# A change to a kernel

A Trainium2 kernel in raw Bass. Each change is traced through the code before it is run; then its result is given, and at the end why.

## The inputs

From the reference program:

~~~python
kernel_name = 'mk_xattn_ffn_d2_seqx_r4_b75a77'
~~~

The reference program's inputs, by name, type and shape:

~~~text
x: float32 [16, 256, 256]
ctx_1024: float32 [16, 256, 256]
L0_ffn_gate_w: float32 [256, 8]
L0_ffn_gate_b: float32 [8]
L0_ffn_w1: float32 [8, 256, 1024]
L0_ffn_b1: float32 [8, 1024]
L0_ffn_w2: float32 [8, 1024, 256]
L0_ffn_b2: float32 [8, 256]
L1_xattn_w_q: float32 [256, 256]
L1_xattn_w_kv: float32 [512, 256]
L1_xattn_w_out: float32 [256, 256]
L1_xattn_b_out: float32 [256]
L1_ffn_w1: float32 [1024, 256]
L1_ffn_b1: float32 [1024]
L1_ffn_w2: float32 [256, 1024]
L1_ffn_b2: float32 [256]
~~~

## The kernel

This version passes the check below. Parts that the changes do not touch are left out, as marked.

~~~python
from contextlib import ExitStack
import concourse.bass as bass
from concourse import mybir
F32 = mybir.dt.float32
F32R = mybir.dt.float32r
F16 = mybir.dt.float16
FP8 = mybir.dt.float8e4
I32 = mybir.dt.int32
U32 = mybir.dt.uint32
ACT = mybir.ActivationFunctionType
ALU = mybir.AluOpType
AX = mybir.AxisListType
P = 128
BATCHES, SEQ, DIM = 16, 256, 256
HEADS = 16
DH = DIM // HEADS
EXPERTS, HID, TOP = 8, 1024, 2
TOKENS = BATCHES * SEQ
TILES = TOKENS // P
QT = SEQ // P
KC = DIM // P
FC = HID // P
PAIRS = HEADS // 2
STACK = 64
SHIFT = 3 * DH
GROUPS = HEADS // 4
VW = 32
ST = 2
SLOT_ROWS = ST * P
SLOT_TILES = TOKENS * TOP // SLOT_ROWS + EXPERTS - 1
# ... lines 31 to 36 stand in the diff
EPS = 1e-5
SCALE = DH ** -0.5
def wait(eng, sem, value):
    if isinstance(value, int) and value <= 0:
        return
    eng.wait_ge(sem, value)
def alone(eng):
    eng.nop(nofuse=True)
class Step:
    def __init__(self, t, n, u, t0):
        self.t, self.n, self.u, self.t0 = t, n, u, t0
    def shift(self, k):
# ... lines 49 to 63 left out
        self.at = {use: (n % banks, n // banks) for n, use in enumerate(uses)}
# ... lines 65 to 67 left out
def has(b):
    return 0 <= b < BATCHES
def first_attention(nc, const, dram, weights, raw, kvT, ctx_in, ctx_loaded):
    FIRST, END = -5, BATCHES + 2
    PARTS = 3 * 16
    MAX_ROW = STACK - 1
# ... lines 74 to 83 left out
    with ExitStack() as ctx:
        def sb(name, shape, dt=F32):
            return ctx.enter_context(nc.sbuf_tensor(f"{name}_0", shape, dt))
        def sem(name):
            return ctx.enter_context(nc.semaphore(f"{name}_0"))
# ... lines 89 to 122 left out
        ln_step, rstd_ready, normed_ready = sem("ln_step"), sem("rstd_ready"), sem("normed_ready")
        ln2_step, rstd2_ready, norm2_ready = sem("ln2_step"), sem("rstd2_ready"), sem("norm2_ready")
        recip_done, y_ready = sem("recip_done"), sem("y_ready")
        stored, norm2_stored = several(2, sem, "stored"), several(2, sem, "norm2_stored")
# ... lines 127 to 132 stand in the diff
            bank, turn = spares.place(use)
            wait(eng, freed[bank], turn)
            return bank
        def full_spare(eng, use):
# ... lines 137 to 159 left out
        def _(sp):
            def load_x(a):
                wait(sp, normed_ready, (a - 1) * QT)
                if a >= 8:
                    sp.wait_ge(y_ready, (a - 7) * QT)
# ... lines 165 to 173 left out
            def stack(dst, cut, blocks, done):
                for j, part in enumerate(blocks):
                    sp.dma_start(dst[j:P:4, :, :], cut[:, part, :, :].bitcast(F32)).then_inc(done, 16)
# ... lines 177 to 186 left out
            def stack_neg(m):
                read_spare(sp, ("negT", m))
                for par in range(2):
                    at = STACK * par + MAX_ROW
                    sp.dma_start(q_stack[m % 4][at:at + 1, :, :], neg_rows[m % 2][PAIRS * par:PAIRS * (par + 1), :, :]
                                 ).then_inc(neg_stacked[m % 2], 16)
            def body(b):
# ... lines 194 to 204 left out
                if has(b + 1):
                    stack_neg(b + 1)
                if has(b + 3):
                    stack_q(b + 3)
# ... lines 209 to 222 stand in the diff
            for u in range(2):
                sp.wait_ge(stored[u], BATCHES // 2 * 16)
                sp.wait_ge(norm2_stored[u], BATCHES // 2 * 16)
        @block.gpsimd
        def _(pool):
            def split_k(a):
# ... lines 229 to 234 left out
                nc.gpsimd.tensor_tensor(k_cut[a % 2][:, 1], k_in[a % 2][:], k_cut[a % 2][:, 0].bitcast(F32),
                                        ALU.subtract).then_inc(k_cut_step, 1)
# ... lines 237 to 239 left out
            def apply(src, dst, rs, mv, rs_ready, done, t):
                pool.wait_ge(rs_ready, t + 1)
                for q in range(QT):
                    nc.gpsimd.tensor_scalar(dst(q), src(q), mv[:, q, 0:1], rs[:, q:q + 1],
                                            ALU.subtract, ALU.mult).then_inc(done, 1)
            def residual(d):
# ... lines 246 to 248 left out
                for q in range(QT):
                    read_spare(pool, (("out", q), d))
                    nc.gpsimd.tensor_tensor(y_out[d % 2][:, q, :], att[d % 2][:, q, :], x_in[d % 8][:, q, :],
                                            ALU.add).then_inc(y_ready, 1)
# ... lines 253 to 268 stand in the diff
            def weights_lo(w, n):
                pool.wait_ge(w_hi, n + 1)
                nc.gpsimd.tensor_tensor(w[1][:], raw[:], w[0][:].bitcast(F32), ALU.subtract).then_inc(w_lo, 1)
# ... lines 272 to 280 stand in the diff
                if has(b + 4):
                    power(var_eps, rstd, ln_step, rstd_ready, b + 4)
                if has(b + 4) and b + 4 >= RAMP:
                    full_spare(pool, ("qT", b + 2))
# ... lines 285 to 409 left out
        def _(act):
            act.dma_start(gate_w[:], dram["gate_w"].rearrange("(c p) e -> p c e", p=P)).then_inc(const_loaded, 16)
            act.dma_start(gate_b[:], dram["gate_b"].partition_broadcast(P)).then_inc(const_loaded, 16)
            def clear_k(u):
                nc.scalar.activation(k_stack[u][:].bitcast(F32R), const["max_rows"][:].unsqueeze(2).to_broadcast([P, PAIRS, SEQ]),
                                     ACT.Copy).then_inc(k_zeroed, 1)
            def k_hi_out(a):
# ... lines 417 to 420 left out
                nc.scalar.activation(k_cut[a % 2][:, 0], k_in[a % 2][:], ACT.Copy).then_inc(k_cut_step, 1)
# ... lines 422 to 426 left out
            def pv_out(b, gg):
# ... lines 428 to 430 left out
                nc.scalar.activation(outT[b % 2][:, gg, :], spare[bank][:, 0:SEQ], ACT.Copy).then_inc(freed[bank], 1)
            def neg_out(m):
# ... lines 433 to 435 left out
                nc.scalar.activation(neg_rows[m % 2][:, 0, :], spare[bank][0:HEADS, 0:SEQ], ACT.Copy).then_inc(freed[bank], 1)
            def q_hi_out(a):
# ... lines 438 to 440 left out
                nc.scalar.activation(q_cut[a % 2][:, 0], spare[bank][:].rearrange("p (c n) -> p c n", c=KC), ACT.Copy).then_inc(q_hi, 1)
            def norm2_out(f):
# ... lines 443 to 445 left out
                nc.scalar.activation(norm2T[:], spare[bank][:], ACT.Copy).then_inc(freed[bank], 1)
            def body(b):
                if has(b + 4) and b + 4 < 4:
# ... lines 449 to 460 stand in the diff
                    if g == 0:
                        if has(b - 1):
                            pv_out(b - 1, 3)
# ... lines 464 to 477 left out
        def _(dve):
# ... lines 479 to 484 left out
            def ln_stats(src, s6, step):
                for q in range(QT):
                    nc.vector.bn_stats(s6[:, q, :], src[:, q, :]).then_inc(step, 1)
            def ln_var(s6, mv, veps, step, done, t):
                wait(dve, done, t * QT)
                dve.wait_ge(step, t * LN_STEPS + QT)
                alone(dve)
                for q in range(QT):
                    nc.vector.bn_aggr(mv[:, q, :], s6[:, q, :]).then_inc(step, 1)
                dve.wait_ge(step, t * LN_STEPS + 2 * QT)
                nc.vector.tensor_scalar(veps[:], mv[:, :, 1], EPS, None, ALU.add).then_inc(step, 1)
# ... lines 496 to 564 left out
def second_attention(nc, const, dram, weights):
    FIRST, END = -6, BATCHES + 2
    PARTS = 3 * 16
    MAX_ROW = STACK - 1
# ... lines 569 to 581 left out
    with ExitStack() as ctx:
        def sb(name, shape, dt=F32):
            return ctx.enter_context(nc.sbuf_tensor(f"{name}_1", shape, dt))
        def sem(name):
            return ctx.enter_context(nc.semaphore(f"{name}_1"))
# ... lines 587 to 618 left out
        gathered, scaled, x2_step, biased = several(2, sem, "gathered"), sem("scaled"), sem("x2_step"), sem("biased")
# ... lines 620 to 649 left out
        def _(sp):
# ... lines 651 to 676 left out
            def stack_neg(m):
                read_spare(sp, ("negT", m))
                for par in range(2):
                    at = STACK * par + MAX_ROW
# ... lines 681 to 1077 left out
def constants(nc, const):
    with ExitStack() as ctx:
        made = ctx.enter_context(nc.semaphore("const_made"))
        block = ctx.enter_context(nc.Block())
        @block.gpsimd
        def _(pool):
            nc.gpsimd.memset(const["ident"][:], 0.0).then_inc(made, 1)
            nc.gpsimd.memset(const["neg_half"][:], -0.5).then_inc(made, 1)
            nc.gpsimd.iota(const["rank"][:], pattern=[[-1, EXPERTS]], base=EXPERTS, channel_multiplier=0,
                           allow_small_or_imprecise_dtypes=True).then_inc(made, 1)
            nc.gpsimd.iota(const["slot_tile"][:], pattern=[[SLOT_ROWS, SLOT_TILES]], base=0, channel_multiplier=0,
                           allow_small_or_imprecise_dtypes=True).then_inc(made, 1)
            pool.wait_ge(made, 4)
            nc.gpsimd.affine_select(out=const["ident"][:], in_=const["ident"][:], compare_op=ALU.not_equal, fill=1.0,
                                    base=0, pattern=[[-1, P]], channel_multiplier=1).then_inc(made, 1)
            pool.wait_ge(made, 5)
            nc.gpsimd.tensor_copy(const["ident_r"][:], const["ident"][:]).then_inc(made, 1)
            nc.gpsimd.tensor_tensor(const["max_rows"][:], const["ident"][:, STACK - 1:STACK], const["ident"][:, P - 1:P], ALU.add).then_inc(made, 1)
            pool.wait_ge(made, 7)
def load_expert(eng, dram, expert_w, e, place, loaded):
    eng.dma_start(expert_w["w1"][:, :, place, :], dram["e_w1"][e].rearrange("(c p) f -> p c f", p=P)).then_inc(loaded, 16)
    eng.dma_start(expert_w["w2"][1][:, :, place, :].bitcast(F32), dram["e_w2"][e].rearrange("(c p) d -> p c d", p=P)).then_inc(loaded, 16)
LOADS = 2 * 16
# ... lines 1101 to 1104 left out
def gather_rows(pool, const, dram, n, rows, done):
    for q in range(ST):
        j = n * ST + q
        pool.indirect_dma_start(out=rows[:, q, :], out_offset=None, in_=dram["norm2"],
                                in_offset=bass.IndirectOffsetOnAxis(ap=const["token"][:, j:j + 1], axis=0)).then_inc(done, 16)
def store_rows(pool, dram, n, staging, gathered, staged):
    pool.wait_ge(gathered[n % 2], (staged_before(n) + 1) * ST * 16)
    wait(pool, staged[n % 2], staged_before(n) * 16)
    pool.dma_start(dram["slots_in"][n * SLOT_ROWS:(n + 1) * SLOT_ROWS, :].rearrange("(q p) d -> p q d", p=P),
                   staging[n % STAGES][:]).then_inc(staged[n % 2], 16)
def gather_tiles(pool, const, dram, tiles, staging, gathered, staged):
    for n in tiles:
        wait(pool, staged[n % 2], (staged_before(n - STAGES) + 1) * 16 if n > STAGES else 0)
        gather_rows(pool, const, dram, n, staging[n % STAGES], gathered[n % 2])
# ... lines 1119 to 1125 stand in the diff
        def sem(name):
            return ctx.enter_context(nc.semaphore(name))
        TE = [P, TILES, EXPERTS]
# ... lines 1129 to 1139 stand in the diff
        counts = [sb(f"counts{k}", [P, PAD + TILES, EXPERTS], F32R) for k in range(3)]
        ends = [sb(f"ends{k}", [P, EPAD + EXPERTS]) for k in range(3)]
        rounded, base = sb("rounded", [P, EXPERTS]), sb("base", [P, EXPERTS])
        in_expert = sb("in_expert", TE)
        slot_f, row_f, block_f = [sb(name, [P, TOP, TILES]) for name in ("slot_f", "row_f", "block_f")]
        gap, ratio, denom = sb("gap", [P, TILES]), sb("ratio", [P, TILES]), sb("denom", [P, TILES])
        passed = sb("passed", [P, SLOT_TILES, EXPERTS - 1])
        expert_f, place_f, over_f = [sb(n, [P, SLOT_TILES]) for n in ("expert_f", "place_f", "over_f")]
        c_cut = [sb(f"ctx_cut{u}", [P, 2, KC, SEQ], F32R) for u in range(CUTS)]
        k_out = [sb(f"k_out{u}", [P, KC, SEQ]) for u in range(OUTS)]
        v_out = [sb(f"v_out{u}", [P, QT, HEADS, VW]) for u in range(OUTS)]
        w2 = expert_w["w2"]
# ... lines 1152 to 1224 stand in the diff
                    k = 0
                    for c in range(KC):
                        for w, a in ((0, 0), (0, 1), (1, 0)):
                            last = nc.tensor.matmul(k_ps[b % 2][:, c_out, :], kvT[w][:, c, c_out * P:(c_out + 1) * P],
                                                    c_cut[b % CUTS][:, a, c, :], start=(k == 0), stop=(k == 3 * KC - 1))
                            k += 1
                last.then_inc(kv_filled, 1)
                if has(b - 2):
                    pe.wait_ge(kv_ready, 2 * (b - 2) + 2)
                for q in range(QT):
                    k = 0
                    for c in range(KC):
                        for a, w in ((0, 0), (0, 1), (1, 0)):
                            last = nc.tensor.matmul(v_ps[b % 2][:, q, :], c_cut[b % CUTS][:, a, c, q * P:(q + 1) * P],
                                                    kvT[w][:, c, DIM:2 * DIM], start=(k == 0), stop=(k == 3 * KC - 1))
                            k += 1
# ... lines 1241 to 1251 stand in the diff
                for j in range(GROUP):
                    last = nc.tensor.matmul(table_ps[:, 0:BLOCKS], is_row[g % ROWS][:, j, :], block_token[g % ROWS][:, j, :],
                                            start=(g == 0 and j == 0), stop=(g == GROUPS_OF_ROWS - 1 and j == GROUP - 1))
                last.then_inc(rows_used, 1)
# ... lines 1256 to 1262 left out
        def _(dve):
            n_step = 0
            def link(instruction):
                nonlocal n_step
                n_step += 1
                instruction.then_inc(step, 1)
                dve.wait_ge(step, n_step)
            V = nc.vector
# ... lines 1271 to 1277 left out
            for s in range(TOP):
                link(V.tensor_reduce(best[s][:], left, AX.X, ALU.max))
                link(V.tensor_tensor(mark[:], left, over_experts(best[s][:]), ALU.is_equal))
                link(V.tensor_tensor(mark[:], mark[:], rank_b, ALU.mult))
                link(V.tensor_reduce(first_of[:], mark[:], AX.X, ALU.max))
                link(V.tensor_tensor(onehot[:, s], rank_b, over_experts(first_of[:]), ALU.is_equal))
# ... lines 1284 to 1305 stand in the diff
            while shift < EXPERTS:
                dst = 1 if src != 1 else 2
                link(V.tensor_tensor(ends[dst][:, EPAD:], ends[src][:, EPAD:], ends[src][:, EPAD - shift:EPAD + EXPERTS - shift], ALU.add))
                src, shift = dst, 2 * shift
# ... lines 1310 to 1321 left out
            per_group = TILES // GROUP
            for g in range(GROUPS_OF_ROWS):
                s, tiles = g // per_group, slice(g % per_group * GROUP, (g % per_group + 1) * GROUP)
                def over(ap, n):
# ... lines 1326 to 1337 stand in the diff
            link(V.tensor_reduce(expert_f[:], passed[:], AX.X, ALU.add))
            dve.wait_ge(rows_used, GROUPS_OF_ROWS)
            V.tensor_copy(const["token"][:], table_ps[:, 0:BLOCKS]).then_inc(token_ready, 1)
            link(V.tensor_copy(const["expert"][:], expert_f[:]))
# ... lines 1342 to 1345 left out
            link(V.tensor_scalar(const["ends"][:], end, 1.0 / SLOT_ROWS, None, ALU.mult))
            link(V.tensor_copy(const["slot"][:], slot_f[:]))
            dve.wait_ge(w_hi, 1)
            V.tensor_tensor(w2[1][:, :, 0, :], w2[1][:, :, 0, :].bitcast(F32), w2[0][:, :, 0, :].bitcast(F32),
                            ALU.subtract).then_inc(weights_ready, 1)
            for c in range(KC):
                dve.wait_ge(w1_hi, c + 1)
                V.tensor_tensor(first_tile["w1"][1][:, c, :], expert_w["w1"][:, c, 0, :], first_tile["w1"][0][:, c, :].bitcast(F32),
                                ALU.subtract).then_inc(w1_ready, 1)
            dve.wait_ge(ratio_ready, 1)
            link(V.tensor_scalar(denom[:], ratio[:], 1.0, None, ALU.add))
            link(V.reciprocal(const["route_w"][:, 0, :], denom[:]))
# ... lines 1358 to 1386 stand in the diff
        def sem(name):
            return ctx.enter_context(nc.semaphore(name))
        def two(make, name, *a):
            return [make(f"{name}{u}", *a) for u in range(2)]
# ... lines 1391 to 1395 left out
        w1 = [[first_tile["w1"][k], sb(f"tile_w1_{s}1", [P, KC, HID], F32R)] for k, s in enumerate(("hi", "lo"))]
# ... lines 1397 to 1407 left out
        y_filled, y_ready = sem("y_filled"), sem("slot_y_ready")
        expert_loaded, w_hi = sem("expert_loaded"), sem("expert_hi")
# ... lines 1410 to 1412 left out
        def has(t):
            return not isinstance(t, int) or 0 <= t < SLOT_TILES
# ... lines 1415 to 1429 left out
        def _(sp):
            def body(b):
                n = b.shift(1)
                if has(n.t) and n.t0 > 0:
                    e = sp.value_load(const["expert"][0:1, bass.ds(n.t, 1)], min_val=0, max_val=EXPERTS - 1)
                    sp.wait_ge(weights_ready, e + 1)
                    alone(sp)
                    wait(sp, xT_filled, n.t - 1)
                    alone(sp)
# ... lines 1439 to 1458 stand in the diff
                nc.gpsimd.tensor_tensor(w2[1][:, :, place, :], w2[1][:, :, place, :].bitcast(F32),
# ... lines 1460 to 1469 stand in the diff
                if e < 6:
                    gather_tiles(pool, const, dram, range(tiles_at[e - 1], tiles_at[e]), staging, gathered, staged)
                load(e)
                split(e)
        @block.tensor
        def _(pe):
            places = OfTiles(pe, "place", PLACES)
            def turn_x(n):
                if n.t0 == 0:
                    pe.wait_ge(first_tile["gathered"], ST * 16)
# ... lines 1480 to 1501 left out
            def down(o):
                place = places.of(o)
                wait(pe, y_ready, o.t - 1)
# ... lines 1505 to 1559 left out
                nc.vector.tensor_tensor(w1[1][n.u][:, c, :], of_place(expert_w["w1"], c, places.of(n)),
                                        w1[0][n.u][:, c, :].bitcast(F32), ALU.subtract).then_inc(w1_ready, 1)
# ... lines 1562 to 1595 left out
def feed_forward(nc, const, dram, weights):
# ... lines 1597 to 1599 left out
    with ExitStack() as ctx:
        def sb(name, shape, dt=F32):
            return ctx.enter_context(nc.sbuf_tensor(name, shape, dt))
        def sem(name):
            return ctx.enter_context(nc.semaphore(name))
# ... lines 1605 to 1623 left out
        y_filled, y_ready, out_ready = sem("f_y_filled"), sem("f_y_ready"), sem("f_out_ready")
        first, loop_first, loop_end, end = -1, 2, CHUNKS - 2, CHUNKS + 1
        block = ctx.enter_context(nc.Block())
        def has(t):
            return not isinstance(t, int) or 0 <= t < CHUNKS
# ... lines 1629 to 1658 left out
        def _(pe):
# ... lines 1660 to 1679 left out
            def down(b, q):
# ... lines 1681 to 1687 left out
                    last = nc.tensor.matmul(y_ps[q][:, 0:DIM], h8[b.u][:, f, q * P:(q + 1) * P], weights["w2T"][:, f, :],
                                            start=(f == 0), stop=(f == FC - 1))
# ... lines 1690 to 1702 left out
        def _(act):
            def body(b):
                n = b.shift(1)
                if has(b.t):
                    wait(act, y_filled, (b.t - 1) * CT)
                    for f in range(FC):
                        act.wait_ge(h_filled, b.t * FC + f + 1)
                        alone(act)
                        nc.scalar.activation(h8[b.u][:, f, :], h_ps[f % 2][:], ACT.Relu, bias=weights["b1T"][:, f:f + 1],
                                             saturate=False).then_inc(h_ready, 1)
# ... lines 1713 to 1719 left out
        def _(dve):
# ... lines 1721 to 1744 left out
            def body(b):
# ... lines 1746 to 1750 left out
                if has(b.t):
                    wait(dve, out_ready, (b.t - 1) * CT)
                    for q in range(CT):
                        dve.wait_ge(y_filled, b.t * CT + q + 1)
                        nc.vector.tensor_tensor(out16[b.u][:, q, :], y_ps[q][:, 0:DIM], b2_16[:], ALU.add).then_inc(y_ready, 1)
            run_bodies(dve, body, first, loop_first, loop_end, end)
def build(nc, dram, phases=5):
    with ExitStack() as ctx:
        def sb(name, shape, dt=F32):
            return ctx.enter_context(nc.sbuf_tensor(name, shape, dt))
        const = {
            "ident": sb("ident", [P, P]), "ident_r": sb("ident_r", [P, P], F32R),
            "neg_half": sb("neg_half", [P, 4]), "max_rows": sb("max_rows", [P, 1]),
            "rank": sb("rank", [P, EXPERTS]), "slot_tile": sb("slot_tile", [P, SLOT_TILES]),
            "logits": sb("all_logits", [P, TILES, EXPERTS]),
            "route_w": sb("route_w", [P, TOP, TILES]), "slot": sb("slot", [P, TOP, TILES], U32),
            "token": sb("token_of_slot", [P, BLOCKS], U32),
            "expert": sb("expert_of_tile", [P, SLOT_TILES], I32), "place": sb("place_of_tile", [P, SLOT_TILES], I32),
            "ends": sb("ends_of_experts", [P, EXPERTS], I32),
        }
        weights = {
            "qoT": [sb(f"qoT_{s}", [P, KC, 2 * DIM], F32R) for s in ("hi", "lo")],
            "w2T": sb("w2T", [P, FC, DIM], FP8), "b1T": sb("f_b1T", [P, FC]),
        }
        constants(nc, const)
        with ExitStack() as moe:
            def mb(name, shape, dt=F32):
                return moe.enter_context(nc.sbuf_tensor(name, shape, dt))
            def sem(name):
# ... lines 1780 to 1786 stand in the diff
            raw, ctx_own = mb("raw", [P, KC, 2 * DIM]), [mb(f"ctx_in{u}", [P, KC, SEQ]) for u in range(CTX - 2)]
            ctx_in = [t[:] for t in ctx_own] + [raw[:, u, :].rearrange("p (c n) -> p c n", c=KC) for u in range(2)]
            ctx_loaded = [sem(f"ctx_loaded{u}") for u in range(CTX)]
            first_attention(nc, const, dram, weights, raw, kvT, ctx_in, ctx_loaded)
            if phases < 2:
                return
            expert_w = {
                "w1": mb("e_w1", [P, KC, PLACES, HID]),
# ... lines 1795 to 1811 stand in the diff
        second_attention(nc, const, dram, weights)
        if phases < 5:
            return
        feed_forward(nc, const, dram, weights)
# ... lines 1816 to 1821 left out
def program(nc, shapes, phases=5):
    dram = {}
    for name, short in NAMES.items():
        ap = nc.dram_tensor(f"in_{name}", shapes[name], F32, kind="ExternalInput").ap()
        dram[short] = ap.rearrange("b s d -> (b s) d") if short in ("x", "ctx") else ap
    dram["out"] = nc.dram_tensor("out", (BATCHES, SEQ, DIM), F32, kind="ExternalOutput").ap().rearrange("b s d -> (b s) d")
    for name, rows in (("x1", TOKENS), ("norm2", TOKENS), ("slots_in", SLOTS), ("slots_out", SLOTS), ("x3", TOKENS)):
        dram[name] = nc.dram_tensor(name, (rows, DIM), F32, kind="Internal").ap()
    dram["k_compact"] = nc.dram_tensor("in_k_compact", (BATCHES, P, KC, SEQ), F32, kind="ExternalInput").ap()
# ... lines 1831 to 1833 left out
        dram[name] = nc.dram_tensor(f"in_{name}", shape, F32, kind="ExternalInput").ap()
    dram["k1_compact"] = nc.dram_tensor("k1_compact", (BATCHES, P, KC, SEQ), F32, kind="Internal").ap()
    dram["v1_wide"] = nc.dram_tensor("v1_wide", (TOKENS, HEADS * VW), F32, kind="Internal").ap()
# ... lines 1837 to 1865 left out
~~~

## The check

Each version is built for the chip and then run in the instruction-level simulator with its race detector on. The run must end, and the outputs must be finite and agree with the reference within bounds. A version can fail by a data race, a semaphore race, a deadlock, NaN or inf, wrong values, a read of memory that it has not written, or a refusal by the build. The simulator fills memory that was never written with NaN and refuses most reads of bytes that still belong to an earlier tile.

## Change 1, to the kernel above

~~~diff
--- before.py
+++ after.py
@@ -31,6 +31,7 @@
 SLOTS = SLOT_TILES * SLOT_ROWS
 PLACES = 3
 BLOCKS = SLOT_TILES * ST
+IOTAS = (0, P), (P, BLOCKS), (P + BLOCKS, TILES)
 CTX = 4
 TO_SLOTS, TO_BLOCK = 2.0 ** 31, 2.0 ** 30 + P
 COLUMNS = TO_SLOTS, float(SLOT_ROWS), TO_BLOCK
@@ -127,6 +128,8 @@
         w_loaded, w_hi, w_lo = sem("w_loaded"), sem("w_hi"), sem("w_lo")
         masks_made = sem("masks_made")
         qoT = weights["qoT"]
+        def half_w2(w, h):
+            return w[:, h * (FC // 2):(h + 1) * (FC // 2), :].rearrange("p (c f) d -> p c (f d)", c=KC)
         def tiled(ap, t):
             return ap[t * SEQ:(t + 1) * SEQ, :].rearrange("(q p) d -> p q d", p=P)
         def free_spare(eng, use):
@@ -209,14 +212,23 @@
                 if has(b - 1):
                     sp.wait_ge(y_ready, b * QT)
                     sp.dma_start(tiled(dram["x1"], b - 1), y_out[(b - 1) % 2][:]).then_inc(stored[(b - 1) % 2], 16)
-                if b == 2:
+                if b == 1:
                     sp.dma_start(raw[:], dram["w_kv_T"]).then_inc(w_loaded, 16)
-                elif b == 7:
+                elif b == 6:
                     sp.wait_ge(w_lo, 1)
                     sp.dma_start(raw[:], dram["w_qo_T"]).then_inc(w_loaded, 16)
-                elif b == BATCHES - 2:
+                elif b == 11:
                     sp.wait_ge(w_lo, 2)
-                    for n in range(CTX):
+                    sp.dma_start(raw[:], half_w2(dram["f_w2_T"], 0)).then_inc(w_loaded, 16)
+                elif b == 13:
+                    sp.wait_ge(w_hi, 3)
+                    sp.dma_start(raw[:], half_w2(dram["f_w2_T"], 1)).then_inc(w_loaded, 16)
+                elif b == 14:
+                    for n in range(CTX - 2):
+                        sp.dma_start(ctx_in[n], dram["k_compact"][n]).then_inc(ctx_loaded[n], 16)
+                elif b == 16:
+                    sp.wait_ge(w_hi, 4)
+                    for n in range(CTX - 2, CTX):
                         sp.dma_start(ctx_in[n], dram["k_compact"][n]).then_inc(ctx_loaded[n], 16)
             for b in range(FIRST, END):
                 body(b)
@@ -253,16 +265,13 @@
             def make_masks():
                 nc.gpsimd.memset(const["ones"][:].bitcast(F32), 1.0).then_inc(masks_made, 1)
                 nc.gpsimd.memset(const["not_earlier"][:].bitcast(F32), -1.0).then_inc(masks_made, 1)
-                nc.gpsimd.iota(const["row_iota"][:], pattern=[[1, P]], base=0, channel_multiplier=0,
-                               allow_small_or_imprecise_dtypes=True).then_inc(masks_made, 1)
-                nc.gpsimd.iota(const["block_iota"][:], pattern=[[P, BLOCKS]], base=0, channel_multiplier=0,
-                               allow_small_or_imprecise_dtypes=True).then_inc(masks_made, 1)
-                nc.gpsimd.iota(const["token_f"][:], pattern=[[P, TILES]], base=0, channel_multiplier=1,
-                               allow_small_or_imprecise_dtypes=True).then_inc(masks_made, 1)
+                for (at, n), step, down in zip(IOTAS, (1, P, P), (0, 0, 1)):
+                    nc.gpsimd.iota(const["iotas"][:, at:at + n], pattern=[[step, n]], base=0, channel_multiplier=down,
+                                   allow_small_or_imprecise_dtypes=True).then_inc(masks_made, 1)
                 pool.wait_ge(masks_made, 5)
                 nc.gpsimd.affine_select(out=const["not_earlier"][:], in_=const["not_earlier"][:].bitcast(F32),
                                         compare_op=ALU.is_ge, fill=0.0, base=0, pattern=[[-1, P]], channel_multiplier=1).then_inc(masks_made, 1)
-                nc.gpsimd.tensor_scalar(const["v_pad"][:], const["row_iota"][:, 0:VW], float(DH), None, ALU.is_equal).then_inc(masks_made, 1)
+                nc.gpsimd.tensor_scalar(const["v_pad"][:], const["iotas"][:, 0:VW], float(DH), None, ALU.is_equal).then_inc(masks_made, 1)
                 for k, value in enumerate(COLUMNS):
                     nc.gpsimd.memset(const["column"][:, k:k + 1], value).then_inc(masks_made, 1)
                 pool.wait_ge(masks_made, 7 + len(COLUMNS))
@@ -272,9 +281,9 @@
             def body(b):
                 if b == 3:
                     make_masks()
-                elif b == 5:
+                elif b == 4:
                     weights_lo(kvT, 0)
-                elif b == 10:
+                elif b == 9:
                     weights_lo(qoT, 1)
                 if has(b + 3) and b + 3 >= RAMP:
                     split_k(b + 3)
@@ -449,12 +458,16 @@
                     clear_k(b + 4)
                 if has(b + 3) and b + 3 < RAMP:
                     k_hi_out(b + 3)
-                if b == 4:
+                if b == 3:
                     act.wait_ge(w_loaded, 16)
                     nc.scalar.activation(kvT[0][:], raw[:], ACT.Copy).then_inc(w_hi, 1)
-                elif b == 9:
+                elif b == 8:
                     act.wait_ge(w_loaded, 32)
                     nc.scalar.activation(qoT[0][:], raw[:], ACT.Copy).then_inc(w_hi, 1)
+                elif b in (12, 14):
+                    h = (b - 12) // 2
+                    act.wait_ge(w_loaded, 48 + 16 * h)
+                    nc.scalar.activation(half_w2(weights["w2T"], h), raw[:], ACT.Copy, saturate=False).then_inc(w_hi, 1)
                 for g in range(PAIRS):
                     if has(b):
                         exp(b, g)
@@ -1119,7 +1132,7 @@
         if n > tiles[0]:
             store_rows(pool, dram, n - 1, staging, gathered, staged)
     store_rows(pool, dram, tiles[-1], staging, gathered, staged)
-def routing(nc, const, dram, expert_w, weights, weights_ready, staging, gathered, staged, first_tile, kvT, ctx_in, ctx_loaded):
+def routing(nc, const, dram, expert_w, weights, weights_ready, early_loaded, staging, gathered, staged, first_tile, kvT, ctx_in, ctx_loaded):
     with ExitStack() as ctx:
         def sb(name, shape, dt=F32):
             return ctx.enter_context(nc.sbuf_tensor(name, shape, dt))
@@ -1129,11 +1142,11 @@
         PAD, EPAD = TILES // 2, EXPERTS // 2
         GROUP = 8
         GROUPS_OF_ROWS = TOP * TILES // GROUP
-        TABLE_AFTER = {5: (0,), 6: (1,), 7: (2, 3), 8: (4, 5), 9: (6, 7)}
+        TABLE_AFTER = {5: (0,), 6: (1,), 7: (2, 3), 8: (4,), 9: (5, 6), 10: (7,)}
         CUTS = 4
         OUTS = 4
         ROWS = 4
-        GATHER_AFTER = 12
+        GATHER_AFTER = 13
         masked, mark = sb("masked", TE), sb("mark", TE)
         onehot, picked = [sb(name, [P, TOP, TILES, EXPERTS]) for name in ("onehot", "picked")]
         best, first_of = [sb(f"best{s}", [P, TILES]) for s in range(TOP)], sb("first_of", [P, TILES])
@@ -1152,73 +1165,90 @@
         is_row, block_token = [[w2[0][:, :, 1 + k, at:at + n] for k in range(2)] +
                                [sb(f"{name}{k}", [P, GROUP, n], F32R)[:] for k in range(2, ROWS)]
                                for name, at, n in (("is_row", 0, P), ("block_token", P, BLOCKS))]
-        raw2 = expert_w["w1"][:, 0, 1:3, :].rearrange("p a (f d) -> p (a f) d", d=DIM)
         rank_ps = ctx.enter_context(nc.psum_tensor("rank_ps", [P, 512], F32))
         table_ps = ctx.enter_context(nc.psum_tensor("table_ps", [P, 512], F32))
         k_ps, v_ps = [[ctx.enter_context(nc.psum_tensor(f"{name}_ps{u}", [P, 2, SEQ], F32)) for u in range(2)] for name in ("k", "v")]
-        raw2_loaded, bias_loaded, weights_loaded, w_hi = sem("raw2_loaded"), sem("bias_loaded"), sem("weights_loaded"), sem("expert_hi_ready")
-        step, gap_ready, ratio_ready = sem("step"), sem("gap_ready"), sem("ratio_ready")
-        taken_ready, summed, counted, zeros_made = sem("taken_ready"), sem("summed"), sem("counted"), sem("zeros_made")
+        bias_loaded, weights_loaded, w_hi, iotas_ready = sem("bias_loaded"), sem("weights_loaded"), sem("expert_hi_ready"), sem("iotas_ready")
+        step, ratio_ready = sem("step"), sem("ratio_ready")
+        counts_step, counted, zeros_made = sem("counts_step"), sem("counted"), sem("zeros_made")
         rows_ready, rows_used, token_ready = sem("rows_ready"), sem("rows_used"), sem("token_ready")
         kv_stored = [sem(f"kv_stored{u}") for u in range(OUTS)]
-        c_step, kv_filled, kv_ready, wide_made = sem("ctx_step"), sem("kv_filled"), sem("kv_ready"), sem("wide_made")
+        c_hi, c_lo, kv_filled, kv_ready, wide_made = sem("ctx_hi"), sem("ctx_lo"), sem("kv_filled"), sem("kv_ready"), sem("wide_made")
+        TAKEN, GAP, SUMMED = 1, 2, 3
         w1_hi, w1_ready = first_tile["w1_hi"], first_tile["w1_ready"]
+        TOTALS, IOTA = slice(TILES * EXPERTS, (TILES + 1) * EXPERTS), (TILES + 1) * EXPERTS
+        row_iota, block_iota, token_f = [rank_ps[:, IOTA + at:IOTA + at + n] for at, n in IOTAS]
         def total(k):
             return counts[k][:, PAD:, :]
         block = ctx.enter_context(nc.Block())
         @block.sync
         def _(sp):
-            for n in range(CTX, BATCHES):
-                sp.wait_ge(c_step, (n - CTX + 1) * 2)
-                sp.dma_start(ctx_in[n % CTX], dram["k_compact"][n]).then_inc(ctx_loaded[n % CTX], 16)
-                if n == 6:
-                    sp.dma_start(raw2, dram["f_w2_T"]).then_inc(raw2_loaded, 16)
-                elif n == 9:
+            def store_kv(b):
+                sp.wait_ge(kv_ready, 2 * b + 2)
+                sp.dma_start(dram["k1_compact"][b], k_out[b % OUTS][:]).then_inc(kv_stored[b % OUTS], 16)
+                sp.dma_start(dram["v1_wide"][b * SEQ:(b + 1) * SEQ, :].rearrange("(q p) (h r) -> p q h r", p=P, r=VW),
+                             v_out[b % OUTS][:]).then_inc(kv_stored[b % OUTS], 16)
+            for b in range(BATCHES):
+                if has(b + CTX):
+                    sp.wait_ge(c_lo, b + 1)
+                    sp.dma_start(ctx_in[b % CTX], dram["k_compact"][b + CTX]).then_inc(ctx_loaded[b % CTX], 16)
+                if has(b - 2):
+                    store_kv(b - 2)
+                if b == 5:
                     sp.dma_start(weights["b1T"][:], dram["f_b1_T"]).then_inc(bias_loaded, 16)
                     sp.dma_start(expert_w["b1T"][:], dram["e_b1_T"]).then_inc(bias_loaded, 16)
                     sp.dma_start(expert_w["b2"][:], dram["e_b2"].rearrange("e d -> (e d)").partition_broadcast(P)).then_inc(bias_loaded, 16)
+                elif b == 12:
+                    load_expert(sp, dram, expert_w, 1, 1, early_loaded)
+            store_kv(BATCHES - 2)
+            store_kv(BATCHES - 1)
             sp.wait_ge(bias_loaded, 48)
+            for u in range(OUTS):
+                sp.wait_ge(kv_stored[u], BATCHES // OUTS * 32)
         @block.scalar
         def _(act):
-            def store_kv(b):
-                act.wait_ge(kv_ready, 2 * b + 2)
-                act.dma_start(dram["k1_compact"][b], k_out[b % OUTS][:]).then_inc(kv_stored[b % OUTS], 16)
-                act.dma_start(dram["v1_wide"][b * SEQ:(b + 1) * SEQ, :].rearrange("(q p) (h r) -> p q h r", p=P, r=VW),
-                              v_out[b % OUTS][:]).then_inc(kv_stored[b % OUTS], 16)
-            load_expert(act, dram, expert_w, 0, 0, weights_loaded)
-            for u in range(OUTS):
+            def ctx_hi(n):
+                act.wait_ge(ctx_loaded[n % CTX], (n // CTX + 1) * 16)
+                if has(n - CUTS):
+                    act.wait_ge(kv_filled, (n - CUTS + 1) * QT)
+                nc.scalar.activation(c_cut[n % CUTS][:, 0], ctx_in[n % CTX], ACT.Copy).then_inc(c_hi, 1)
+            def pad_v(u):
                 nc.scalar.activation(v_out[u][:].rearrange("p q h r -> p (q h) r"),
                                      const["v_pad"][:].unsqueeze(1).to_broadcast([P, QT * HEADS, VW]), ACT.Copy).then_inc(wide_made, 1)
+            ctx_hi(0)
+            ctx_hi(1)
+            load_expert(act, dram, expert_w, 0, 0, weights_loaded)
+            nc.scalar.activation(rank_ps[:, IOTA:IOTA + P + BLOCKS + TILES], const["iotas"][:], ACT.Copy).then_inc(iotas_ready, 1)
+            ctx_hi(2)
+            ctx_hi(3)
+            pad_v(0)
+            pad_v(1)
             for b in range(BATCHES):
                 if b == 2:
-                    act.wait_ge(gap_ready, 1)
+                    act.wait_ge(counts_step, GAP)
                     nc.scalar.activation(ratio[:], gap[:], ACT.Exp).then_inc(ratio_ready, 1)
                 elif b == 6:
                     act.wait_ge(weights_loaded, LOADS)
                     nc.scalar.activation(w2[0][:, :, 0, :], w2[1][:, :, 0, :].bitcast(F32), ACT.Copy).then_inc(w_hi, 1)
                 elif b in (8, 9):
                     nc.scalar.activation(first_tile["w1"][0][:, b - 8, :], expert_w["w1"][:, b - 8, 0, :], ACT.Copy).then_inc(w1_hi, 1)
-                elif b == 11:
-                    act.wait_ge(raw2_loaded, 16)
-                    nc.scalar.activation(weights["w2T"][:], raw2, ACT.Copy, saturate=False)
                 if has(b - OUTS):
                     act.wait_ge(kv_stored[b % OUTS], b // OUTS * 32)
                 else:
                     act.wait_ge(wide_made, b + 1)
                 act.wait_ge(kv_filled, 2 * b + 1)
                 nc.scalar.activation(k_out[b % OUTS][:], k_ps[b % 2][:], ACT.Copy).then_inc(kv_ready, 1)
-                if has(b - 1):
-                    store_kv(b - 1)
                 act.wait_ge(kv_filled, 2 * b + 2)
                 nc.scalar.activation(v_out[b % OUTS][:, :, :, 0:DH], v_ps[b % 2][:].rearrange("p q (h d) -> p q h d", d=DH),
                                      ACT.Copy).then_inc(kv_ready, 1)
-            store_kv(BATCHES - 1)
-            for u in range(OUTS):
-                act.wait_ge(kv_stored[u], BATCHES // OUTS * 32)
+                if has(b + CUTS):
+                    ctx_hi(b + CUTS)
+                if b + 2 < OUTS:
+                    pad_v(b + 2)
         @block.tensor
         def _(pe):
             def project(b):
-                pe.wait_ge(c_step, (b + 1) * 2)
+                pe.wait_ge(c_lo, b + 1)
                 if has(b - 2):
                     pe.wait_ge(kv_ready, 2 * (b - 2) + 1)
                 for c_out in range(KC):
@@ -1241,11 +1271,12 @@
                 last.then_inc(kv_filled, 1)
             def rank():
                 ranks = rank_ps[:, 0:TILES * EXPERTS]
-                pe.wait_ge(taken_ready, 1)
+                pe.wait_ge(iotas_ready, 1)
+                pe.wait_ge(counts_step, TAKEN)
                 nc.tensor.matmul(ranks, const["not_earlier"][:], total(0).rearrange("p t e -> p (t e)"), start=True, stop=False)
-                pe.wait_ge(summed, 1)
+                pe.wait_ge(counts_step, SUMMED)
                 nc.tensor.matmul(ranks, const["ones"][:], total(1).rearrange("p t e -> p (t e)"), start=False, stop=True)
-                nc.tensor.matmul(rank_ps[:, TILES * EXPERTS:(TILES + 1) * EXPERTS], const["ones"][:], counts[1][:, PAD + TILES - 1, :],
+                nc.tensor.matmul(rank_ps[:, TOTALS], const["ones"][:], counts[1][:, PAD + TILES - 1, :],
                                  start=True, stop=True).then_inc(counted, 1)
             def table(g):
                 pe.wait_ge(rows_ready, g + 1)
@@ -1284,22 +1315,22 @@
                 if s == 0:
                     link(V.scalar_tensor_tensor(masked[:], onehot[:, 0], -3.0e38, logits, ALU.mult, ALU.add))
                     left = masked[:]
-            V.tensor_tensor(total(0), onehot[:, 0], onehot[:, 1], ALU.add).then_inc(taken_ready, 1)
-            V.tensor_tensor(gap[:], best[1][:], best[0][:], ALU.subtract).then_inc(gap_ready, 1)
-            dve.wait_ge(taken_ready, 1)
+            V.tensor_tensor(total(0), onehot[:, 0], onehot[:, 1], ALU.add).then_inc(counts_step, 1)
+            V.tensor_tensor(gap[:], best[1][:], best[0][:], ALU.subtract).then_inc(counts_step, 1)
+            dve.wait_ge(counts_step, TAKEN)
             dve.wait_ge(zeros_made, 6)
             src, shift = 0, 1
             while shift < TILES:
                 dst = 1 if src != 1 else 2
                 V.tensor_tensor(total(dst), total(src).bitcast(F32), counts[src][:, PAD - shift:PAD + TILES - shift, :].bitcast(F32),
-                                ALU.add).then_inc(summed if 2 * shift == TILES else step, 1)
+                                ALU.add).then_inc(counts_step if 2 * shift == TILES else step, 1)
                 if 2 * shift < TILES:
                     n_step += 1
                     dve.wait_ge(step, n_step)
                 src, shift = dst, 2 * shift
             EW = [P, EXPERTS]
             dve.wait_ge(counted, 1)
-            link(V.scalar_tensor_tensor(rounded[:], rank_ps[:, TILES * EXPERTS:(TILES + 1) * EXPERTS], (SLOT_ROWS - 1) / 2,
+            link(V.scalar_tensor_tensor(rounded[:], rank_ps[:, TOTALS], (SLOT_ROWS - 1) / 2,
                                         column(0, EW), ALU.add, ALU.add))
             link(V.scalar_tensor_tensor(ends[0][:, EPAD:], rounded[:], -TO_SLOTS, column(1, EW), ALU.add, ALU.max))
             src, shift = 0, 1
@@ -1326,12 +1357,12 @@
                     return ap.unsqueeze(2).to_broadcast([P, GROUP, n])
                 wait(dve, rows_used, g - ROWS + 1)
                 n_step += 1
-                V.tensor_tensor(block_token[g % ROWS], const["block_iota"][:].unsqueeze(1).to_broadcast([P, GROUP, BLOCKS]),
+                V.tensor_tensor(block_token[g % ROWS], block_iota.unsqueeze(1).to_broadcast([P, GROUP, BLOCKS]),
                                 over(block_f[:, s, tiles], BLOCKS), ALU.is_equal).then_inc(step, 1)
-                V.tensor_tensor(is_row[g % ROWS], const["row_iota"][:].unsqueeze(1).to_broadcast([P, GROUP, P]),
+                V.tensor_tensor(is_row[g % ROWS], row_iota.unsqueeze(1).to_broadcast([P, GROUP, P]),
                                 over(row_f[:, s, tiles], P), ALU.is_equal)
                 dve.wait_ge(step, n_step)
-                V.tensor_tensor(block_token[g % ROWS], block_token[g % ROWS].bitcast(F32), over(const["token_f"][:, tiles], BLOCKS),
+                V.tensor_tensor(block_token[g % ROWS], block_token[g % ROWS].bitcast(F32), over(token_f[:, tiles], BLOCKS),
                                 ALU.mult).then_inc(rows_ready, 1)
             link(V.tensor_tensor(passed[:], const["slot_tile"][:].unsqueeze(2).to_broadcast([P, SLOT_TILES, EXPERTS - 1]),
                                  end[:, 0:EXPERTS - 1].unsqueeze(1).to_broadcast([P, SLOT_TILES, EXPERTS - 1]), ALU.is_ge))
@@ -1358,29 +1389,25 @@
             link(V.tensor_tensor(const["route_w"][:, 1, :], const["route_w"][:, 0, :], ratio[:], ALU.mult))
         @block.gpsimd
         def _(pool):
-            def split_ctx(n):
-                pool.wait_ge(ctx_loaded[n % CTX], (n // CTX + 1) * 16)
-                if has(n - CUTS):
-                    pool.wait_ge(kv_filled, (n - CUTS + 1) * QT)
-                nc.gpsimd.tensor_copy(c_cut[n % CUTS][:, 0], ctx_in[n % CTX]).then_inc(c_step, 1)
-                pool.wait_ge(c_step, 2 * n + 1)
+            def ctx_lo(n):
+                pool.wait_ge(c_hi, n + 1)
                 nc.gpsimd.tensor_tensor(c_cut[n % CUTS][:, 1], ctx_in[n % CTX], c_cut[n % CUTS][:, 0].bitcast(F32),
-                                        ALU.subtract).then_inc(c_step, 1)
-            split_ctx(0)
+                                        ALU.subtract).then_inc(c_lo, 1)
+            ctx_lo(0)
             for k in range(3):
                 nc.gpsimd.memset(counts[k][:, 0:PAD, :].bitcast(F32), 0.0).then_inc(zeros_made, 1)
                 nc.gpsimd.memset(ends[k][:, 0:EPAD], 0.0).then_inc(zeros_made, 1)
             for n in range(1, GATHER_AFTER + 1):
-                split_ctx(n)
+                ctx_lo(n)
             pool.wait_ge(token_ready, 1)
             alone(pool)
             gather_rows(pool, const, dram, 0, first_tile["x"], first_tile["gathered"])
             gather_rows(pool, const, dram, 1, staging[1], gathered[1])
-            split_ctx(GATHER_AFTER + 1)
+            ctx_lo(GATHER_AFTER + 1)
             store_rows(pool, dram, 1, staging, gathered, staged)
             for n in range(GATHER_AFTER + 2, BATCHES):
-                split_ctx(n)
-def experts(nc, const, dram, expert_w, weights_ready, staging, gathered, staged, first_tile):
+                ctx_lo(n)
+def experts(nc, const, dram, expert_w, weights_ready, early_loaded, staging, gathered, staged, first_tile):
     with ExitStack() as ctx:
         def sb(name, shape, dt=F32):
             return ctx.enter_context(nc.sbuf_tensor(name, shape, dt))
@@ -1439,20 +1466,24 @@
                     sp.wait_ge(staged[n.u], loaded(n))
                     alone(sp)
                     sp.dma_start(x[n.u][:], tiled(dram["slots_in"], n.t)).then_inc(x_loaded[n.u], 16)
+                    if n.t0 == 1:
+                        load_expert(sp, dram, expert_w, 2, 2, early_loaded)
             run_bodies(sp, body, first, loop_first, loop_end, end)
             for u in range(2):
                 sp.wait_ge(y_stored[u], (SLOT_TILES + 1 - u) // 2 * 16)
         @block.gpsimd
         def _(pool):
             def load(e):
-                if e >= PLACES:
-                    done = pool.value_load(const["ends"][0:1, e - PLACES:e - PLACES + 1], min_val=1, max_val=SLOT_TILES)
-                    pool.wait_ge(y_ready, done)
-                    alone(pool)
+                done = pool.value_load(const["ends"][0:1, e - PLACES:e - PLACES + 1], min_val=1, max_val=SLOT_TILES)
+                pool.wait_ge(y_ready, done)
+                alone(pool)
                 load_expert(pool, dram, expert_w, e, e % PLACES, expert_loaded)
             def split(e):
                 n, place = e - 1, e % PLACES
-                pool.wait_ge(expert_loaded, (n + 1) * LOADS)
+                if e < PLACES:
+                    pool.wait_ge(early_loaded, e * LOADS)
+                else:
+                    pool.wait_ge(expert_loaded, (e - PLACES + 1) * LOADS)
                 w2 = expert_w["w2"]
                 nc.gpsimd.tensor_copy(w2[0][:, :, place, :], w2[1][:, :, place, :].bitcast(F32)).then_inc(w_hi, 1)
                 pool.wait_ge(w_hi, n + 1)
@@ -1460,10 +1491,8 @@
                                         w2[0][:, :, place, :].bitcast(F32), ALU.subtract).then_inc(weights_ready, 1)
             TILES_OF_ONE = TOKENS // SLOT_ROWS
             tiles_at = [EARLY_TILES, 6, 10, TILES_OF_ONE, 2 * TILES_OF_ONE, SLOT_TILES]
-            load(1)
             gather_tiles(pool, const, dram, range(tiles_at[0], tiles_at[1]), staging, gathered, staged)
             split(1)
-            load(2)
             gather_tiles(pool, const, dram, range(tiles_at[1], tiles_at[2]), staging, gathered, staged)
             split(2)
             for e in range(3, EXPERTS):
@@ -1780,7 +1809,7 @@
                 return moe.enter_context(nc.semaphore(name))
             const |= {
                 "ones": mb("ones", [P, P], F32R), "not_earlier": mb("not_earlier", [P, P], F32R),
-                "row_iota": mb("row_iota", [P, P]), "block_iota": mb("block_iota", [P, BLOCKS]), "token_f": mb("token_f", [P, TILES]),
+                "iotas": mb("iotas", [P, P + BLOCKS + TILES]),
                 "v_pad": mb("v_pad", [P, VW]), "column": mb("column", [P, len(COLUMNS)]),
             }
             kvT = [mb(f"kvT_{s}", [P, KC, 2 * DIM], F32R) for s in ("hi", "lo")]
@@ -1795,17 +1824,17 @@
                 "w2": [mb(f"e_w2_{s}", [P, FC, PLACES, DIM], F32R) for s in ("hi", "lo")],
                 "b1T": mb("e_b1T", [P, EXPERTS * FC]), "b2": mb("e_b2", [P, EXPERTS * DIM]),
             }
-            weights_ready = sem("expert_weights_ready")
+            weights_ready, early_loaded = sem("expert_weights_ready"), sem("early_experts_loaded")
             gathered, staged = [[sem(f"{name}{u}") for u in range(2)] for name in ("slots_gathered", "slots_staged")]
             staging = [mb(f"staging{k}", [P, ST, DIM]) for k in range(STAGES)]
             first_tile = {
                 "x": mb("slot_x0", [P, ST, DIM]), "w1": [mb(f"tile_w1_{s}0", [P, KC, HID], F32R) for s in ("hi", "lo")],
                 "gathered": sem("first_tile_gathered"), "w1_hi": sem("tile_w1_hi"), "w1_ready": sem("tile_w1_ready"),
             }
-            routing(nc, const, dram, expert_w, weights, weights_ready, staging, gathered, staged, first_tile, kvT, ctx_in, ctx_loaded)
+            routing(nc, const, dram, expert_w, weights, weights_ready, early_loaded, staging, gathered, staged, first_tile, kvT, ctx_in, ctx_loaded)
             if phases < 3:
                 return
-            experts(nc, const, dram, expert_w, weights_ready, staging, gathered, staged, first_tile)
+            experts(nc, const, dram, expert_w, weights_ready, early_loaded, staging, gathered, staged, first_tile)
         weights["w1T"] = [sb(f"w1T_{s}", [P, KC, HID], F32R) for s in ("hi", "lo")]
         if phases < 4:
             return
~~~

### Trace

1. Hunks in order.
- `IOTAS` = (0,128),(128,78),(206,32), since SLOT_TILES = 39 and BLOCKS = 78.
- `half_w2` views half of an [P,8,256] tensor as [P,2,512].
- The SP schedule of `raw` moves to b = 1, 6, 11, 13; `ctx_in[0..1]` load at 14 and `ctx_in[2..3]` at 16.
- `make_masks` writes one `iotas` tensor. `weights_lo` moves to b = 4 and 9. ACT moves to b = 3 and 8, and casts w2 halves at 12 and 14.
- Routing: `TABLE_AFTER` and `GATHER_AFTER` change, `raw2` goes, and the iotas go to `rank_ps`. `counts_step` replaces three semaphores. `c_hi`/`c_lo` replace `c_step`. `store_kv` moves to SP. Expert 1 loads on SP under `early_loaded`.
- Experts: SP loads expert 2 at `n.t0 == 1`; `split` waits on `early_loaded` for e < 3.
- Build: allocation and signatures follow.

2. `raw` chain. SP b=1 gives w_loaded 16. ACT b=3 reads it (w_hi 1), Pool b=4 reads it (w_lo 1), and SP b=6 waits w_lo 1. Then 32, w_hi 2 and w_lo 2 follow. SP b=11 waits w_lo 2 and gives 48; ACT b=12 gives w_hi 3. SP b=13 waits w_hi 3 and gives 64; ACT b=14 gives w_hi 4. SP b=16 waits w_hi 4 before overwriting `raw` through `ctx_in[2..3]`. Each reload is behind the last reader, and each w_loaded total is reached before the next load is issued.

3. Can ACT b=12 and SP b=11 wait on each other? SP b=11 first needs `y_ready` 22, the residual of batch 10, whose last attention part is `pv_out(10, 3)` in ACT body 11. That comes before ACT body 12. SP b=13 needs the residual of batch 12, so ACT is already past body 12 and w_hi 3 is met. ACT b=14 needs SP b=13, which needs ACT body 13 only. No cycle shows in the printed lines.

4. Shapes. `f_w2_T` formerly filled a [P,8,256] view, so its half is [P,4,256], viewed as [P,2,512], equal to `raw`. The fp8 output is a half of `w2T` in the same order. `w2T` lives in `build`, outside the phase, so it stays allocated.

5. Iotas. Two memsets and three iotas make 5 on `masks_made`, as waited. `iotas[:, 0:VW]` is the row iota. In PSUM, IOTA = 33*8 = 264 and 264+238 = 502 of 512 columns, one bank. ACT writes fp32, which is legal. Does the `start=True` matmul on that bank destroy them? The Trainium skill's PSUM page states that only bits are cleared and unwritten bytes keep their data, so they survive. PE waits `iotas_ready` before touching the bank, and DVE reads after `counted`, which follows. Each DVE operation has one PSUM input (`block_iota`, `row_iota`, `token_f`), the other being SBUF. `table_ps` is a different bank.

6. `counts_step`. DVE increments it for total(0), then gap, then the shift=16 sum: values 1, 2, 3. One in-order compute engine produces all of them, so waits for 1, 2 and 3 each name one instruction. Shifts 1, 2, 4, 8, 16 end in total(1), as `rank` reads.

7. ctx cuts. `ctx_hi(0)` writes slot 0, `ctx_lo(0)` waits c_hi 1, and `project(0)` waits c_lo 1. SP b=0 waits c_lo 1 and loads n=4; `ctx_hi(4)` waits ctx_loaded[0] 32 and kv_filled 2. Middle, n=9: kv_filled 12 covers project(5), the last user of slot 1. Last, n=15: SP b=11 waits c_lo 12. The lo half is written after c_hi, so it inherits the kv_filled wait.

8. Does Pool's stop at `token_ready` block anything? It has made c_lo 14 by then, SP needs only 12, and PE reaches project(10) and table 7. `TABLE_AFTER` names 0 to 7 once each. ACT b=9 issues `ctx_hi(13)`. This passes through.

9. Stores. `store_kv(0)` in SP b=2 waits kv_ready 2. ACT b=4 waits kv_stored[0] 32, which that store gives. SP's end waits 128 per semaphore, four stores of 32. `pad_v(2)` and `pad_v(3)` follow bodies 0 and 1, before the waits for 3 and 4.

10. Expert 1's early load writes w1 place 1 and w2[1] place 1. `is_row` and `block_token` borrow w2[0], and `raw2`, which borrowed w1, is gone. No overlap shows.

11. `early_loaded`. SP b=12 of routing issues two DMAs, 32 in total. The end of SP's block waits `bias_loaded` and `kv_stored`, not `early_loaded`. In experts, SP at `n.t0 == 1` waits `weights_ready` e+1, where tile 1 normally belongs to expert 0 and so needs only DVE's first increment. It also waits `staged[n.u]`, then issues `load_expert(sp, ..., 2, 2, early_loaded)`, another 32.

12. Is load(2) ordered after load(1)'s completion? The only printed wait on `early_loaded` is in Pool's `split`, and nothing passes from `split(1)` to SP before the load when e = 0. Pool's `wait_ge(early_loaded, 32)` can then be met by 16 from one DMA of expert 1 and 16 from expert 2, or by partial counts. The Trainium skill's DMA page says completion is not FIFO per issuing engine and that two in-flight DMAs sharing a semaphore can satisfy a wait early. The shared SP queue gives no cover. The later `kv_stored` waits concern other DMAs.

13. Could the old code do the same? There `load(1)`, `split(1)`'s wait and `load(2)` were in one Pool order, so 32 was consumed before more could come. The change removed that order. Some other pipelined DMAs here, such as those on `ctx_loaded`, use a semaphore per slot.

14. Rest of experts. For e=3, `expert_loaded` 1*LOADS matches the first Pool load, and `ends[0]` is read as before. Whether `t0 == 1` falls in an unrolled body rests on `loop_first`, which is left out.

15. Weighing. Deadlock, PSUM content and buffer reuse all close. The open item is `early_loaded`: two loads in flight on one semaphore with an intermediate wait at 32. In real timing expert 1 has probably landed long before, so values would be right. A detector that goes by ordering should report a semaphore race. A simulator that treats the SP queue as completing in order would let it through.

Verdict before the run: it fails with a semaphore race (chance of passing: 40 in 100).

### Result

The version passed the check. It also gave the right result on a Trainium2 chip.

## Why change 1 passed

A near version failed with a data race:

~~~text
PsumBankConflict: PSUM bank conflict (core 0): PE WRITE(rank_ps) and the earlier Activation WRITE(rank_ps) both use PSUM bank 0, partitions 0-31, and nothing orders them: the earlier instruction is Activation instruction #258 and engine PE is only synchronized with Activation instructions through #255.
Prior Instruction I-5199 : ACT Activation out=[dt.float32@rank_ps_set+264:[[512, 128], [1, 238]]] in=[dt.float32@iotas_set:[[238, 128], [1, 238]], 0, 1, 0] func=ActivationFunctionType.Copy  update:S[iotas_ready]++1
[cut]
~~~

From that version to this one (the hunks that bear on the fault; 4 others are left out):

~~~diff
--- before.py
+++ after.py
@@ -1271,7 +1272,8 @@
             def rank():
                 ranks = rank_ps[:, 0:TILES * EXPERTS]
-                pe.wait_ge(taken_ready, 1)
+                pe.wait_ge(iotas_ready, 1)
+                pe.wait_ge(counts_step, TAKEN)
                 nc.tensor.matmul(ranks, const["not_earlier"][:], total(0).rearrange("p t e -> p (t e)"), start=True, stop=False)
-                pe.wait_ge(summed, 1)
+                pe.wait_ge(counts_step, SUMMED)
                 nc.tensor.matmul(ranks, const["ones"][:], total(1).rearrange("p t e -> p (t e)"), start=False, stop=True)
                 nc.tensor.matmul(rank_ps[:, TOTALS], const["ones"][:], counts[1][:, PAD + TILES - 1, :],
@@ -1328,5 +1330,4 @@
                 src, shift = dst, 2 * shift
             EW = [P, EXPERTS]
-            dve.wait_ge(iotas_ready, 1)
             dve.wait_ge(counted, 1)
             link(V.scalar_tensor_tensor(rounded[:], rank_ps[:, TOTALS], (SLOT_ROWS - 1) / 2,
~~~

The fragile place is `rank_ps`. ACT now writes the 238 iota columns at 264 to 501, and PE writes ranks and totals at 0 to 263: disjoint columns of one 2 KiB bank. The Trainium skill's PSUM page says two engines in the same bank and quadrant at once collide, whatever the addresses.

The line that orders them is `pe.wait_ge(iotas_ready, 1)`, ahead of the first matmul in `rank()`. The near version lacked it: before its first matmul in `rank()` PE waited only on `taken_ready`, and `iotas_ready` was awaited by DVE, which says nothing to PE. The message names that pair: PE's write to `rank_ps` against the ACT write at `rank_ps_set+264`, with PE synchronized only through Activation #255 and the write being #258.

DVE's own wait could go: `counted` comes from a PE matmul issued after PE's wait, so it implies the iotas are written. The `start=True` matmuls clear only written-bits, so the iota data survives.

Merging three semaphores into `counts_step` is sound: DVE alone raises it, in order, to `TAKEN`, `GAP` and `SUMMED`.

The trace in hindsight. Step 5 closed the real risk correctly. Step 12 went wrong: it dismissed the `kv_stored` waits because they "concern other DMAs".

`load_expert(sp, ..., 1, 1, early_loaded)` is issued at `b == 12`. SP then issues more `store_kv` DMAs and, before its block ends, waits for all of them with `sp.wait_ge(kv_stored[u], BATCHES // OUTS * 32)`. Every one of these transfers has 128 partitions as its slowest dim on both sides, so each uses all 16 engines of SP's row. The DMA page says an engine's semaphore increment lands only after every earlier write from that engine. The full count on a later store therefore implies that expert 1's data and its 32 increments have landed, before expert 2's load can be issued.

The page's "not FIFO" warning is about a later DMA on fewer engines than the earlier one. The trace quoted it without working out k. Step 13 falls with it: the order was moved, not removed.

To carry over. When two loads share a semaphore, look for a full wait on a later DMA of the same queue and count the engines each uses; when a second engine starts writing a PSUM bank, find the wait on the engine that writes it next, even if the columns are disjoint.
